# A change to a kernel

A Trainium2 kernel in raw Bass. Each change is traced through the code before it is run; then its result is given, and at the end why.

## The inputs

The reference program's inputs, by name, type and shape:

~~~text
x: float32 [16, 256, 256]
ctx_1024: float32 [16, 256, 256]
mask_Bx1x1xS2_if1: int32 [16, 1, 1, 256]
L0_attn_ln_w: float32 [256]
L0_attn_ln_b: float32 [256]
L0_attn_w_q: float32 [256, 256]
L0_attn_w_kv: float32 [256, 512]
L0_attn_w_o: float32 [256, 256]
L0_attn_theta: float32 []
L0_xattn_Wq: float32 [256, 256]
L0_xattn_bq: float32 [256]
L0_xattn_Wk: float32 [256, 256]
L0_xattn_bk: float32 [256]
L0_xattn_Wv: float32 [256, 256]
L0_xattn_bv: float32 [256]
L0_xattn_Wo: float32 [256, 256]
L0_xattn_bo: float32 [256]
L0_ffn_W1: float32 [8, 512, 256]
L0_ffn_b1: float32 [8, 512]
L0_ffn_W2: float32 [8, 256, 512]
L0_ffn_b2: float32 [8, 256]
L0_ffn_Wg: float32 [8, 256]
L0_ffn_bg: float32 [8]
L1_attn_q_proj_w: float32 [256, 256]
L1_attn_k_proj_w: float32 [256, 256]
L1_attn_v_proj_w: float32 [256, 256]
L1_attn_b_proj_w: float32 [4, 256]
L1_attn_q_conv_w: float32 [256, 4]
L1_attn_k_conv_w: float32 [256, 4]
L1_attn_v_conv_w: float32 [256, 4]
L1_attn_fir_short_w: float32 [4, 64, 3]
L1_attn_fir_long_w: float32 [4, 64, 31]
L1_attn_fg_w1: float32 [256, 448]
L1_attn_fg_b1: float32 [256]
L1_attn_fg_w2: float32 [4, 256]
L1_attn_fg_b2: float32 [4]
L1_attn_logit_temp: float32 [1]
L1_attn_o_norm_w: float32 [64]
L1_attn_o_proj_w: float32 [256, 256]
L1_ffn_w_gate: float32 [704, 256]
L1_ffn_w_up: float32 [704, 256]
L1_ffn_w_down: float32 [256, 704]
~~~

## The kernel

This version passes the check below. Parts that the changes do not touch are left out, as marked.

~~~python
from contextlib import ExitStack
import numpy as np
import concourse.bass as bass
from concourse import mybir
F32 = mybir.dt.float32
BF16 = mybir.dt.bfloat16
I32 = mybir.dt.int32
U32 = mybir.dt.uint32
ALU = mybir.AluOpType
ACT = mybir.ActivationFunctionType
AX = mybir.AxisListType
NB, S, D = 16, 256, 256
P = 128
T = S // P
C = D // P
# ... lines 16 to 26 left out
FH = FF // 2
FCH = 6
BLK = 16
# ... lines 30 to 39 stand in the diff
               ("fgb1", C), ("onorm", 1)):
    COLS[_n] = (sum(w for _, w in COLS.values()), _w)
for _n, _w in (("bq", D), ("bk", D), ("bv", D), ("bo", D), ("bg", E), ("fgb2", 4), ("theta", 1), ("temp", 1)):
# ... lines 43 to 45 left out
LAG = {"a": 0, "b": 0, "c": 1, "d": 1, "e": 2, "f": 2}
# ... lines 47 to 55 left out
ONE = (["e_in"] + E_
       + ["a_norm", "e_res", "a_proj", "e_apply", "f_in", "a_rope", "f_up0", "a_part1", "f_up1", "a_part2", "a_turnq",
          "f_round0", "a_turnk", "f_round1", "f_down", "f_res", "f_apply"]
       + A_[4:] + ["b_in", "b_ctx", "a_res", "a_apply", "b_x", "b_proj"]
# ... lines 60 to 76 stand in the diff
""".split()
assert [n for n in BODY if n[0] in "efab"] == ONE and [n for n in BODY if n[0] in "cd"] == TWO
def freq_base():
# ... lines 80 to 82 left out
class Signal:
    def __init__(self, sem, per, unit=1):
        self.sem, self.per, self.unit, self.raised = sem, per * unit, unit, 0
    @property
    def up(self):
        self.raised += self.unit
        return self.sem, self.unit
    def __call__(self, b, k=None):
        return self.sem, b * self.per + (self.per if k is None else k * self.unit) + 1
# ... lines 92 to 94 left out
        self.at, self.count = {}, [0] * len(banks)
# ... lines 96 to 108 left out
    def filled(self, name, b):
        k, n = self.at[name]
        return self.full_sem[k], (b + LAG[name[0]]) * self.count[k] + n + 2
    def taken(self, name, b):
        k, n = self.at[name]
        return self.drained_sem[k], (b + LAG[name[0]]) * self.count[k] + n + 2
    def full(self, name):
        return self.full_sem[self.at[name][0]], 1
    def drained(self, name):
        return self.drained_sem[self.at[name][0]], 1
def bank_uses():
    u = []
    def at(segment, *uses):
        u.extend((segment, use, bank) for use, bank in uses)
# ... lines 123 to 163 left out
        if e:
            at(f"c_down{e - 1}", (f"c_y{e - 1}", 6 + (e - 1) % 2))
    at("d_in", ("d_xT", 4))
# ... lines 167 to 175 stand in the diff
                at(f"d_two{s}", (f"d_R{s}{par}", 4 + par))
            at(f"d_two{s}", (f"d_Q{s}{par}", 6 + par))
    at("d_scan0", ("d_w", 4), ("d_u0", 5))
# ... lines 179 to 188 left out
def decoder(nc, d, out):
    ctx = ExitStack()
    with ctx:
        def sb(name, shape, dt=F32):
            return ctx.enter_context(nc.sbuf_tensor(name, shape, dt))
        def sem(name):
            return ctx.enter_context(nc.semaphore(name))
        signals = {}
        def signal(name, per, unit=1):
            signals[name] = Signal(sem(name), per, unit)
            return signals[name]
        bank_t = [ctx.enter_context(nc.psum_tensor(f"bank{k}", [P, 512], F32)) for k in range(8)]
        PS = Banks([t[:, :] for t in bank_t], [sem(f"bank{k}_full") for k in range(8)],
                   [sem(f"bank{k}_drained") for k in range(8)], bank_uses())
# ... lines 203 to 220 left out
        d_fg1 = sb("d_fg1", [P, GI, D])
        d_fg2 = sb("d_fg2", [P, C, 4])
        f_wgu = sb("f_wgu", [P, C, 2 * FF])
# ... lines 224 to 230 stand in the diff
        iota8 = sb("iota8", [P, E])
        parts = sb("parts", [P, 3])
        rope_cos = sb("rope_cos", [P, T, HD])
# ... lines 234 to 236 left out
        mask_all = sb("mask_all", [P, T, NB])
# ... lines 238 to 243 left out
        xTf = sb("xTf", [P, C, S])
# ... lines 245 to 266 left out
        region = sb("region", [P, 11 * 1024])
# ... lines 268 to 275 left out
        c_hb = sub(2 * HC, S).rearrange("p (a k) s -> p a k s", a=2)
# ... lines 277 to 284 left out
        combT = sb("combT", [E, S])
        taken_[0] = 0
        cv = sub(6, S)
# ... lines 288 to 293 stand in the diff
        ss = sb("ss", [P, 2, T, DH])
        rn = sb("rn", [P, 2, T, DH])
        qnT, knT, kbT = (sub(C, S) for _ in range(3))
        A_T = sub(8, P).rearrange("p (a u) s -> p a u s", a=2)
        atT = sub(8, P).rearrange("p (a u) s -> p a u s", a=2)
        pre = region[:, 9 * 1024:9 * 1024 + 6 * (3 + S)].rearrange("p (j s) -> p j s", j=6)
# ... lines 300 to 306 left out
        f_hT = flat_pt[:, (T + 1) * FF:(T + 1) * FF + FCH * S].rearrange("p (c s) -> p c s", c=FCH)
# ... lines 308 to 316 left out
        stored = signal("stored", 1, 16)
        LN = {l: (signal(f"{l}_var", 1), signal(f"{l}_rstd", 1)) for l in ("a0", "a", "b", "c", "d", "e", "f")}
        xo = {n: signal(n, 1) for n in ("h_ready", "x2_ready", "x3_ready", "x4_ready", "x5_ready", "x6_ready", "x7_ready")}
        att = {}
        for l in "abe":
            att[l] = {n: signal(f"{l}_{n}", 1) for n in
                      ("p1", "r1", "p2", "p3", "copies") + (("src",) if l != "e" else ("v",)) + (("shift",) if l != "a" else ())}
        c_diff = signal("c_diff", 1)
        c_exp = signal("c_exp", 1)
        c_comb = signal("c_comb_ready", 1)
        d_cv = signal("d_conv_done", 1)
        d_ev = signal("d_tanh_done", 1)
        d_silu = signal("d_silu_done", 1)
        d_sq = signal("d_squares", 2)
# ... lines 331 to 337 stand in the diff
        d_z = signal("d_logits", 1)
        d_ez = signal("d_gate_exp", 1)
        d_ms = signal("d_mean_squares", 1)
        d_mr = signal("d_rms", 1)
        d_on = signal("d_mixed", 1)
# ... lines 343 to 348 stand in the diff
        s_const = sem("constants_made")
        s_setv = sem("vector_set_up")
        s_seta = sem("scalar_set_up")
# ... lines 352 to 357 stand in the diff
            gens = [layers[l](n - LAG[l]) if l in active else absent(n, l) for l in LAG if l in layers]
            gens = [g for g in gens if g is not None]
            heads = [next(g, None) for g in gens]
            while any(h is not None for h in heads):
                i = min((BODY.index(h), k) for k, h in enumerate(heads) if h is not None)[1]
                heads[i] = next(gens[i], None)
        def batches(eng, layers, absent=lambda n, l: None):
            last = max(LAG.values())
            for n in range(NB + last):
                active = [l for l in LAG if 0 <= n - LAG[l] < NB]
                if len(active) < len(LAG):
                    body(n, layers, active, absent)
                elif n == last:
                    with eng.Fori(last, NB) as i:
                        body(i, layers, active, absent)
        @block.sync
        def _(sp):
            for s in signals.values():
                sp.sem_inc(s.sem, 1)
            for k in range(8):
                sp.sem_inc(PS.full_sem[k], 1)
# ... lines 379 to 385 stand in the diff
            mat(a_wv[:, :, :], "a_wv", s_wa)
            mat(a_wo[:, :, :], "a_wo", s_wa)
            sp.dma_start(raw_gu.rearrange("p (a n) -> p a n", n=D),
                         d["f_gu"].rearrange("(a p) n -> p a n", p=P)).then_inc(s_raw, 16)
            sp.dma_start(raw_dn.rearrange("p (a n) -> p a n", n=FF),
                         d["f_dn"].rearrange("(a p) n -> p a n", p=P)).then_inc(s_raw, 16)
            for i, n in enumerate(("b_wq", "b_wk", "b_wv", "b_wo")):
                mat(b_w[:, i], n, s_wb)
            mat(c_wg[:, :, :], "c_wg", s_wc)
            sp.dma_start(c_b2[:, :], d["c_b2"]).then_inc(s_wc, 16)
            for i, n in enumerate(("d_wq", "d_wk", "d_wv", "d_wo")):
# ... lines 397 to 400 left out
            def at(t, b):
                return t[bass.ds(b, 1)].rearrange("o (t p) n -> p (o t) n", p=P)
            def layer_a(b):
                yield "a_norm"
                sp.wait_ge(*xo["x2_ready"](b, 0))
                sp.dma_start(x1[:, :, :], at(d["x"], b)).then_inc(*x_in.up)
                sp.wait_ge(*xo["x3_ready"](b, 0))
                sp.dma_start(ctxf[:, :, :], at(d["ctx"], b)).then_inc(*ctxf_in.up)
            def layer_c(b):
                for e in range(E):
                    yield "c_in" if e < W_SLOTS else f"c_up{e - 1}"
                    slot = e % W_SLOTS
                    if e < W_SLOTS:
                        sp.wait_ge(*xo["x4_ready"](b, 0))
                    else:
                        sp.wait_ge(*PS.filled(f"c_h{e - W_SLOTS}_1", b))
                    sp.dma_start(c_w1[:, slot], d["c_w1"][e].rearrange("(c p) n -> p c n", p=P)).then_inc(*c_w1in[slot].up)
# ... lines 418 to 423 stand in the diff
                sp.dma_start(ctxb[:, :, :], at(d["ctx"], b)).then_inc(*ctxb_in.up)
            def layer_f(b):
# ... lines 426 to 432 stand in the diff
            n = [0]
            def made(ins):
                n[0] += 1
                ins.then_inc(s_const, 1)
                pool.wait_ge(s_const, n[0])
            made(pool.memset(ident[:, :], 0.0))
            made(pool.affine_select(out=ident[:, :], in_=ident[:, :], compare_op=ALU.not_equal, fill=1.0, base=0,
                                    pattern=[[-1, P]], channel_multiplier=1))
            made(pool.tensor_copy(identb[:, :], ident[:, :]))
            made(pool.memset(ones[:, :], 1.0))
            made(pool.affine_select(out=tri[:, :], in_=ones[:, 0:P], compare_op=ALU.is_ge, fill=0.0, base=0,
                                    pattern=[[1, P]], channel_multiplier=-1))
            made(pool.memset(neghalf[:, :], -0.5))
            made(pool.iota(iota8[:, :], pattern=[[1, E]], base=0, channel_multiplier=0, allow_small_or_imprecise_dtypes=True))
            rest = np.float32(NEG)
            for i in range(3):
                part = np.float32(np.uint32(rest.view(np.uint32) & np.uint32(0xFFFF0000)).view(np.float32))
                made(pool.memset(parts[:, i:i + 1], float(part)))
                rest = np.float32(rest - part)
            assert rest == 0
            for t in range(T):
                made(pool.iota(at_.nm[:, 0, t:t + 1], pattern=[[0, 1]], base=P * t, channel_multiplier=1,
                               allow_small_or_imprecise_dtypes=True))
            for i, f in enumerate(freq_base()):
                made(pool.memset(at_.nm[:, 1, i:i + 1], float(f)))
            for a in (at_,):
                made(pool.memset(a.split[:, :, :, :, :], 0.0))
                made(pool.memset(a.split[:, :, 0, :, MASK0:MASK0 + 3], 1.0))
                made(pool.memset(a.split[:, :, 1, :, MAX0:MAX0 + 3], 1.0))
                made(pool.memset(a.v[:, :, :, :], 0.0))
# ... lines 463 to 478 stand in the diff
                pool.tensor_tensor(rstd[g][:, :], ve[g][:, :], neghalf[:, 0:T], ALU.pow).then_inc(*r.up)
            def layer_a(b):
                yield "a_norm"
                rsqrt(b, "a0", "f")
                yield "a_res"
# ... lines 484 to 486 left out
            def layer_c(b):
                yield "c_res"
                rsqrt(b, "c", "b")
            def layer_e(b):
# ... lines 491 to 500 stand in the diff
                                   neghalf[:, 0:8].rearrange("p (t h) -> p t h", t=T), ALU.pow).then_inc(*d_mr.up)
                yield "d_res"
                rsqrt(b, "d", "b")
            def layer_f(b):
                yield "f_res"
                rsqrt(b, "f", "f")
            batches(pool, {"a": layer_a, "c": layer_c, "d": layer_d, "e": layer_e, "f": layer_f})
        @block.tensor
        def _(pe):
            def product(out_ap, pairs):
                for i, (l, r) in enumerate(pairs):
# ... lines 512 to 633 left out
            pe.wait_ge(s_const, CONSTANTS)
# ... lines 635 to 637 left out
            def layer_a(b):
# ... lines 639 to 695 left out
            def layer_c(b):
# ... lines 697 to 741 left out
            def layer_d(b):
# ... lines 743 to 751 left out
                pe.wait_ge(*d_silu(b))
                for i, n in enumerate("qkv"):
                    use = f"d_{n}t"
                    pe.wait_ge(*PS.free(use, b))
                    for t in range(T):
                        for c in range(C):
                            src = vpad[:, c, KL - 1 + t * P:KL - 1 + (t + 1) * P] if n == "v" else cv[:, 2 * i + c, t * P:(t + 1) * P]
                            mm = pe.transpose(PS[use][:, t * D + c * P:t * D + (c + 1) * P], src, ident[:, :])
                    mm.then_inc(*PS.full(use))
                yield "d_chan"
                pe.wait_ge(*d_tok(b))
                turn(b, "d_qT", qn)
                turn(b, "d_kT", kn)
                turn(b, "d_kbT", kb)
# ... lines 766 to 772 stand in the diff
                        pe.wait_ge(*PS.free(f"{name}{par}", b))
                    for u in range(4):
                        t, hp = divmod(u, 2)
                        for par in range(2):
                            use = f"{name}{par}"
                            rows_ = slice(64 * par, 64 * par + 64)
                            mm = pe.matmul(PS[use][:, u * P:(u + 1) * P], lo[rows_, hp, t * P:(t + 1) * P],
# ... lines 780 to 801 stand in the diff
                                mm = pe.matmul(PS[use][:, u * P:(u + 1) * P], TT[:, par, u], P1[:, par, u], start=True, stop=True)
                            mm.then_inc(*PS.full(use))
# ... lines 804 to 810 stand in the diff
                    pe.wait_ge(*PS.taken(f"d_Q{LEVELS - 1}{par}", b))
                hs = [(par, hp, slice(64 * par, 64 * par + 64), slice((2 * hp + par) * DK, (2 * hp + par + 1) * DK))
                      for hp in range(2) for par in range(2)]
                pe.wait_ge(*PS.free("d_w", b))
                for par, hp, half, ch in hs:
                    mm = pe.matmul(PS["d_w"][half, hp * P:(hp + 1) * P], kb[:, 1, ch], TT[:, par, 2 + hp], start=True, stop=True)
                mm.then_inc(*PS.full("d_w"))
                pe.wait_ge(*PS.free("d_u0", b))
                for par, hp, half, ch in hs:
                    mm = pe.matmul(PS["d_u0"][:, ch], TT[:, par, hp], vb[:, 0, ch], start=True, stop=True)
# ... lines 821 to 884 left out
            def layer_e(b):
# ... lines 886 to 898 left out
            def layer_f(b):
# ... lines 900 to 922 left out
                for half in "ab":
                    pe.wait_ge(*PS.taken(f"f_hT{T - 1}{half}", b))
# ... lines 925 to 938 left out
        def _(act):
            for a_ in range(11):
                act.wait_ge(s_setp, 2 + a_)
                act.copy(f_wgu[:, :, a_ * P:(a_ + 1) * P], bank_t[a_ % 2][:, 0:C * P].rearrange("p (c n) -> p c n", c=C)).then_inc(s_seta, 1)
            for j in range(FCH):
                w = min(P, FF - j * P)
                act.wait_ge(s_setp, 13 + j)
                act.copy(f_wd[0:w, j, :], bank_t[(11 + j) % 2][0:w, 0:2 * P]).then_inc(s_seta, 1)
# ... lines 947 to 949 left out
            act.activation(zs[:, 0, 0:1], zs[:, 0, 1:2], ACT.Exp, scale=-1.0).then_inc(s_seta, 1)
# ... lines 951 to 983 left out
            def layer_a(b):
# ... lines 985 to 987 left out
                act.copy(a.v[:, :, :, 0:HD], PS["a_v"].rearrange("p (t h d) -> p t h d", t=T, h=H)).then_inc(*PS.drained("a_v"))
# ... lines 989 to 1027 left out
            def layer_c(b):
# ... lines 1029 to 1035 left out
                act.copy(combT[:, :], PS["c_cT"][0:E, 0:S]).then_inc(*PS.drained("c_cT"))
# ... lines 1037 to 1046 left out
            def layer_d(b):
# ... lines 1048 to 1059 left out
                act.activation(beta[:, :, :], PS["d_b"][:, 0:T * DH].rearrange("p (t h) -> p t h", t=T), ACT.Exp, scale=-1.0)\
                    .then_inc(*PS.drained("d_b"))
                yield "d_silu"
                act.wait_ge(*d_cv(b))
                act.activation(ev[:, :, :], cv[:, :, :], ACT.Tanh).then_inc(*d_ev.up)
                yield "d_token"
                for i, n in enumerate("qk"):
                    act.wait_ge(*PS.filled(f"d_{n}t", b))
                    act.activation(ev[:, 2 * i:2 * i + 2, :], PS[f"d_{n}t"].rearrange("p (c s) -> p c s", c=C), ACT.Square)\
                        .then_inc(*d_sq.up)
                yield "d_chan"
                evac(b, "d_qT", qnT[:, :, :])
                evac(b, "d_kT", knT[:, :, :])
                evac(b, "d_kbT", kbT[:, :, :])
# ... lines 1074 to 1079 stand in the diff
                    .then_inc(*PS.drained("d_w"))
                act.wait_ge(*PS.filled("d_u0", b))
                act.copy(uu[:, 0, :], PS["d_u0"][:, 0:D]).then_inc(*PS.drained("d_u0"))
                yield "d_scan1"
                act.wait_ge(*PS.filled("d_S", b))
                act.copy(Sb[:, :, :], PS["d_S"][:, 0:2 * DK].rearrange("p (h s) -> p h s", h=2)).then_inc(*PS.drained("d_S"))
                yield "d_scan2"
                pairs = lambda x: x[:, 1, :].rearrange("p (hp par d) -> p hp par d", hp=2, par=2)
                for par in range(2):
                    use = f"d_u1{par}"
                    act.wait_ge(*PS.filled(use, b))
                    act.copy(pairs(uu)[:, :, par, :], PS[use][:, 0:2 * DK].rearrange("p (h s) -> p h s", h=2)).then_inc(*PS.drained(use))
                act.wait_ge(*PS.filled("d_o0", b))
                act.copy(dd[:, 0, :], PS["d_o0"][:, 0:D]).then_inc(*PS.drained("d_o0"))
                yield "d_scan3"
                for par in range(2):
                    use = f"d_o1{par}"
                    act.wait_ge(*PS.filled(use, b))
                    act.copy(pairs(dd)[:, :, par, :], PS[use][:, 0:2 * DK].rearrange("p (h s) -> p h s", h=2)).then_inc(*PS.drained(use))
                yield "d_turn"
                act.wait_ge(*PS.filled("d_dT", b))
                act.copy(kbT[:, 0, :], PS["d_dT"][:, 0:S]).then_inc(*d_half.up)
# ... lines 1102 to 1108 left out
                act.activation(zl[:, :, :], zl[:, :, :], ACT.Exp, scale=invtemp[:, 0:1]).then_inc(*d_ez.up)
                yield "d_out"
                evac(b, "d_onT", knT[:, :, :], ACT.Identity, scale=col("onorm"))
            def layer_e(b):
                yield "e_part1"
                act.wait_ge(*ctxb_in(b))
                act.copy(a.v[:, :, :, 0:HD], ctxb[:, :, :].rearrange("p t (h d) -> p t h d", h=H)).then_inc(*att["e"]["v"].up)
# ... lines 1116 to 1130 left out
            def layer_f(b):
                yield "f_in"
                evac(b, "f_xT", xTf[:, :, :])
                for t in range(T):
                    yield f"f_up{t}"
                    for i, half in enumerate("ab"):
                        act.wait_ge(*PS.filled(f"f_g{t}{half}", b))
                        ins = act.activation(f_h[:, t, i * FH:(i + 1) * FH], PS[f"f_g{t}{half}"][:, 0:FH], ACT.Tanh)
                    ins.then_inc(*f_eg.up)
                for t in range(T):
# ... lines 1141 to 1146 left out
                    act.copy(f_hT[0:64, 5, t * P:(t + 1) * P], PS[f"f_hT{t}b"][0:64, 2 * P:3 * P]).then_inc(*PS.drained(f"f_hT{t}b"))
            batches(act, {"a": layer_a, "b": layer_b, "c": layer_c, "d": layer_d, "e": layer_e, "f": layer_f})
        @block.vector
        def _(dve):
# ... lines 1151 to 1156 left out
            def link(g, ins):
                chain[g] += 1
                ins.then_inc(s_chain[g], 1)
                dve.wait_ge(s_chain[g], chain[g])
            def begin(g):
                chain[g] = 0
                dve.sem_clear(s_chain[g])
            def quantise(src, dst, t, step):
                n = src.shape[1]
                blocks = lambda x: x.rearrange("p (k i) -> p k i", i=BLK)
                wide = lambda x: x.unsqueeze(2).to_broadcast([P, n // BLK, BLK])
                sc, rs = f_sc[:, 0, 0:n // BLK], f_sc[:, 1, 0:n // BLK]
                e, m = (x[:, 0:n] for x in t)
                step(dve.tensor_reduce(sc, blocks(src), AX.X, ALU.max, apply_absolute_value=True))
                step(dve.tensor_scalar(sc, sc, 1.0 / 6.0, 1e-12, ALU.mult, ALU.max))
                step(dve.reciprocal(rs, sc))
                step(dve.tensor_scalar(rs, rs, 1.0 - 2.0 ** -24, None, ALU.mult))
                step(dve.tensor_tensor(blocks(e), blocks(src), wide(rs), ALU.mult))
                step(dve.tensor_scalar(m.bitcast(U32), e.bitcast(U32), 0x7F800000, None, ALU.bitwise_and))
                step(dve.tensor_scalar(m, m, 1.0, 1.5 * 2.0 ** 22, ALU.max, ALU.mult))
                step(dve.tensor_tensor(e, e, m, ALU.add))
                step(dve.tensor_tensor(e, e, m, ALU.subtract))
# ... lines 1179 to 1185 stand in the diff
            dve.wait_ge(s_raw, 32)
            raw = raw_gu
            for i in range(4):
                r = raw[:, i * FF:(i + 1) * FF]
                ins = quantise(r, r, (region[:, 0:FF], region[:, FF:2 * FF]), setup)
# ... lines 1191 to 1193 left out
            for i in range(2):
                r = raw2[:, i * FF:(i + 1) * FF]
                ins = quantise(r, r, (region[:, 0:FF], region[:, FF:2 * FF]), setup)
                setup(ins) if i < 1 else ins.then_inc(s_setv, 1)
            dve.wait_ge(s_setv, 4)
            dve.wait_ge(s_const, CONSTANTS)
# ... lines 1200 to 1279 left out
            def shift(b, l, g, a):
# ... lines 1281 to 1283 left out
                for i in range(2):
                    link(g, dve.tensor_copy(m[i], a.nm[:, :, :]))
                    ins = dve.tensor_tensor(a.nm[:, :, :] if i == 0 else m[2], a.nm[:, :, :], m[i], ALU.subtract)
                    link(g, ins) if i == 0 else ins.then_inc(*att[l]["shift"].up)
# ... lines 1288 to 1299 left out
            def layer_a(b):
# ... lines 1301 to 1340 left out
            def layer_b(b):
# ... lines 1342 to 1350 left out
                two = lambda use: PS[use].rearrange("p (t d) -> p t d", t=T)
                dve.wait_ge(*PS.filled("b_k", b))
                dve.tensor_tensor(ks, two("b_k"), wide("bk"), ALU.add).then_inc(*PS.drained("b_k"))
# ... lines 1354 to 1363 left out
                dve.tensor_tensor(qs, two("b_q"), wide("bq"), ALU.add).then_inc(*PS.drained("b_q"))
# ... lines 1365 to 1385 left out
            def layer_c(b):
# ... lines 1387 to 1389 left out
                dve.tensor_tensor(lg[:, :, :], PS["c_gate"][:, 0:T * E].rearrange("p (t e) -> p t e", t=T),
                                  row("bg").unsqueeze(1).to_broadcast([P, T, E]), ALU.add).then_inc(*PS.drained("c_gate"))
# ... lines 1392 to 1400 left out
                dve.tensor_tensor(gw[:, 0, :], top[:, :, 1], top[:, :, 0], ALU.subtract).then_inc(*c_diff.up)
# ... lines 1402 to 1430 left out
            def layer_d(b):
# ... lines 1432 to 1439 left out
                for k in range(3):
                    for j in range(6):
                        if k == 0 and j % 2 == 0:
                            dve.wait_ge(*PS.taken(f"d_{'qkv'[j // 2]}", b))
                        ins = dve.scalar_tensor_tensor(cv[:, j, :], pre[:, j, k:k + S], w[:, j, k:k + 1], cv[:, j, :], ALU.mult, ALU.add)
                    link("b", ins) if k < 2 else ins.then_inc(*d_cv.up)
# ... lines 1446 to 1448 left out
                dve.scalar_tensor_tensor(cv[:, 0:4, :], ev[:, 0:4, :], 1.0, cv[:, 0:4, :], ALU.add, ALU.mult).then_inc(*d_silu.up)
# ... lines 1450 to 1455 left out
                link("b", ins)
# ... lines 1457 to 1461 left out
                yield "d_norm"
                dve.wait_ge(*d_rn(b))
                dve.tensor_tensor(heads_of(kn), bank_heads("d_kt"), per(rn[:, 1]), ALU.mult).then_inc(*PS.drained("d_kt"))
                dve.tensor_tensor(heads_of(qn), bank_heads("d_qt"), per(rn[:, 0]), ALU.mult).then_inc(*PS.drained("d_qt"))
# ... lines 1466 to 1474 stand in the diff
                    dve.wait_ge(*PS.filled(f"d_at{par}", b))
                    dve.tensor_tensor(atT[:, par], units(f"d_at{par}"), tri[:, :].unsqueeze(1).to_broadcast([P, 4, P]), ALU.mult)\
                        .then_inc(*PS.drained(f"d_at{par}"))
                ws = col("firs").rearrange("p (c k) -> p c k", c=C)
                wl = col("firl").rearrange("p (c k) -> p c k", c=C)
                def fir(dst, w_, K, k):
                    for c in range(C):
                        x = vpad[:, c, KL - K + k:KL - K + k + S]
# ... lines 1483 to 1488 left out
                def filters(i, n):
                    for k in range(i * len(taps) // n, (i + 1) * len(taps) // n):
                        ins = fir(*taps[k])
                        if k == len(taps) - 1:
                            ins.then_inc(*d_fir.up)
                        else:
# ... lines 1495 to 1535 stand in the diff
                yield "d_turn"
                dve.wait_ge(*d_half(b))
                dve.tensor_tensor(sums[:, 2, :], kbT[:, 0, :], PS["d_dT"][:, S:2 * S], ALU.add).then_inc(*PS.drained("d_dT"))
                yield "d_logit"
                dve.wait_ge(*PS.filled("d_lg", b))
                dve.tensor_tensor(zl[:, :, :], PS["d_lg"][:, 0:T * 4].rearrange("p (t e) -> p t e", t=T),
                                  row("fgb2").unsqueeze(1).to_broadcast([P, T, 4]), ALU.add).then_inc(*PS.drained("d_lg"))
                dve.wait_ge(*PS.taken("d_lg", b))
                link("b", dve.tensor_reduce(zs[:, 0, :], zl[:, :, :], AX.X, ALU.max))
                four = lambda x: x.unsqueeze(2).to_broadcast([P, T, 4])
                dve.tensor_tensor(zl[:, :, :], zl[:, :, :], four(zs[:, 0, :]), ALU.subtract).then_inc(*d_z.up)
# ... lines 1547 to 1581 left out
            def layer_e(b):
# ... lines 1583 to 1606 left out
            def layer_f(b):
# ... lines 1608 to 1610 left out
                step = lambda ins: link("f", ins)
                flat2 = lambda x: x[:, :, :].rearrange("p t d -> p (t d)")
                quantise(flat2(x6), flat2(yf), (flat2(yf), f_m), step).then_inc(*f_xq.up)
                for t in range(T):
                    yield f"f_up{t}"
                    dve.wait_ge(*f_eg(b, t + 1))
                    for i, half in enumerate("ab"):
                        h = f_h[:, t, i * FH:(i + 1) * FH]
                        dve.scalar_tensor_tensor(h, h, 1.0, PS[f"f_g{t}{half}"][:, 0:FH], ALU.add, ALU.mult)\
                            .then_inc(*PS.drained(f"f_g{t}{half}"))
                    for i, half in enumerate("ab"):
                        dve.wait_ge(*PS.filled(f"f_u{t}{half}", b))
                        dve.wait_ge(*PS.taken(f"f_g{t}{half}", b))
                        h = f_h[:, t, i * FH:(i + 1) * FH]
                        dve.tensor_tensor(h, h, PS[f"f_u{t}{half}"][:, 0:FH], ALU.mult).then_inc(*PS.drained(f"f_u{t}{half}"))
                for t in range(T):
                    yield f"f_round{t}"
                    for half in "ab":
                        dve.wait_ge(*PS.taken(f"f_u{t}{half}", b))
                    if t:
                        dve.wait_ge(*f_hq(b, t))
                    quantise(f_h[:, t, :], f_h[:, t, :], (f_h[:, t, :], f_m), step).then_inc(*f_hq.up)
# ... lines 1633 to 1680 left out
~~~

## The check

Each version is built for the chip and then run in the instruction-level simulator with its race detector on. The run must end, and the outputs must be finite and agree with the reference within bounds. A version can fail by a data race, a semaphore race, a deadlock, NaN or inf, wrong values, a read of memory that it has not written, or a refusal by the build. The simulator fills memory that was never written with NaN and refuses most reads of bytes that still belong to an earlier tile.

## Change 1, to the kernel above

~~~diff
--- before.py
+++ after.py
@@ -30,10 +30,13 @@
 EPS = 1e-5
 NEG = -4.0e9
 LEVELS = 7
+BASE = 4
+BB = 1 << BASE
+NBK = P // BB
 PT_SLOTS = 8
 W_SLOTS = 2
 CONSTANTS_MASK = 7
-CONSTANTS = 54
+CONSTANTS = 54 - 4 * (LEVELS - 2) + 2
 SETUP_V = 6
 COLS, ROWS = {}, {}
 for _n, _w in (("ln_w", C), ("ln_b", C), ("conv", 6 * 4), ("firs", C * KS), ("firl", C * KL), ("b1", E * HC),
@@ -60,17 +63,17 @@
        + attention_segments("b", True) + ["b_res", "b_apply"])
 TWO = (["c_in", "c_gate", "c_comb"] + [n for e in range(E + 1) for n in [f"c_up{e}"][:E - e] + [f"c_down{e - 1}"][:e]]
        + ["c_res", "c_apply"]
-       + ["d_in", "d_proj", "d_conv", "d_silu", "d_token", "d_norm", "d_chan", "d_gram", "d_grams"]
-       + ["d_fir0", "d_pairs"] + [f"d_{n}{s}" for s in range(1, LEVELS) for n in ("one", "fir", "two")]
+       + ["d_in", "d_proj", "d_conv", "d_silu", "d_token", "d_norm", "d_chan", "d_gram", "d_blocks", "d_grams"]
+       + ["d_fir0", "d_place", "d_fir1", "d_fir2", "d_fir3"] + [f"d_{n}{s}" for s in range(BASE, LEVELS) for n in ("one", "fir", "two")]
        + ["d_sums", "d_scan0", "d_scan1", "d_scan2", "d_scan3", "d_turn", "d_gate", "d_gated", "d_logit", "d_weight", "d_mix", "d_ms",
           "d_out", "d_res", "d_apply"])
 BODY = """
 c_in c_gate c_comb e_in e_part1 c_up0 e_part2 c_up1 c_down0 e_turnq c_up2 e_turnk c_down1 c_up3 c_down2 e_max0 c_up4
 c_down3 e_max1 c_up5 e_max2 c_down4 c_up6 c_down5 e_max3 c_up7 e_shift e_again c_down6 e_score0 c_down7 c_res e_score1
 e_weigh0 e_score2 e_weigh1 e_score3 e_weigh2 e_weigh3 c_apply d_in e_out a_norm d_proj e_res a_proj e_apply f_in
-a_rope d_conv f_up0 a_part1 d_silu f_up1 a_part2 d_token a_turnq f_round0 d_norm a_turnk d_chan d_gram f_round1
-d_grams f_down d_fir0 d_pairs d_one1 f_res f_apply a_score0 d_fir1 d_two1 a_score1 a_weigh0 a_score2 d_one2 a_weigh1
-d_fir2 d_two2 a_score3 d_one3 a_weigh2 a_weigh3 d_fir3 d_two3 a_out b_in d_one4 d_fir4 b_ctx a_res d_two4 a_apply
+a_rope d_conv f_up0 a_part1 d_silu f_up1 a_part2 d_token a_turnq f_round0 d_norm a_turnk d_chan d_gram d_blocks f_round1
+d_grams f_down d_fir0 f_res f_apply d_place a_score0 d_fir1 a_score1 a_weigh0 a_score2 a_weigh1
+d_fir2 a_score3 a_weigh2 a_weigh3 d_fir3 a_out b_in d_one4 d_fir4 b_ctx a_res d_two4 a_apply
 d_one5 d_fir5 b_x b_proj d_two5 b_part1 d_one6 b_part2 d_fir6 b_turnq d_two6 b_turnk d_sums d_scan0 d_scan1 b_max0
 d_scan2 b_max1 d_scan3 b_max2 d_turn d_gate b_max3 d_gated b_shift b_again d_logit d_weight d_mix b_score0 b_score1
 b_weigh0 b_score2 b_weigh1 d_ms b_score3 b_weigh2 b_weigh3 d_out b_out d_res b_res b_apply d_apply
@@ -167,9 +170,9 @@
     at("d_proj", ("d_q", 5), ("d_k", 6), ("d_v", 7), ("d_b", 4))
     at("d_token", ("d_qt", 5), ("d_kt", 6), ("d_vt", 7))
     at("d_chan", ("d_qT", 4), ("d_kT", 5), ("d_kbT", 6))
-    at("d_gram", ("d_AT0", 7), ("d_AT1", 4), ("d_A0", 5), ("d_A1", 6))
+    at("d_gram", ("d_AT0", 7), ("d_AT1", 4))
     at("d_grams", ("d_at0", 7), ("d_at1", 4))
-    for s in range(1, LEVELS):
+    for s in range(BASE, LEVELS):
         at(f"d_one{s}", (f"d_P{s}0", 4), (f"d_P{s}1", 5))
         for par in range(2):
             if s < LEVELS - 1:
@@ -224,7 +227,8 @@
         f_wd = sb("f_wd", [P, FCH, D])
         ident = sb("ident", [P, P])
         identb = sb("identb", [P, P], BF16)
-        lev_mask = sb("lev_mask", [P, LEVELS, P])
+        lev_mask = sb("lev_mask", [P, LEVELS - 1 - BASE, P])
+        eye = sb("eye", [P // 2, BB, BB])
         tri = sb("tri", [P, P])
         ones = sb("ones", [P, S])
         neghalf = sb("neghalf", [P, 16])
@@ -288,6 +292,10 @@
         ev = sub(6, S)
         vpad = sb("vpad", [P, C, KL - 1 + S])
         Tm, TT, P1 = (region[:, i * 1024:(i + 1) * 1024].rearrange("p (a u s) -> p a u s", a=2, u=4) for i in range(3))
+        low = region[0:P // 2, 2048:3072]
+        blkX, blkT, blkU = (low[:, i * 256:(i + 1) * 256].rearrange("p (r c) -> p r c", r=BB) for i in range(3))
+        blkT2 = low[:, 256:768]
+        blk_tmp = low[:, 768:832]
         sums = region[:, 2048:2048 + 3 * S].rearrange("p (a s) -> p a s", a=3)
         fshort, flong, qn, kn, kb, vb, vt, uu, dd = (sub(2, S) for _ in range(9))
         beta = sb("beta", [P, T, DH])
@@ -331,7 +339,12 @@
         d_ss = signal("d_square_sums", 1)
         d_rn = signal("d_norms", 1)
         d_tok = signal("d_tokens_ready", 1)
-        d_T0 = signal("d_inverse_begun", 1)
+        d_gram_out = signal("d_gram_stored", 1, 16)
+        d_blocks_in = signal("d_blocks_in", NBK, 16)
+        d_blocks_inv = signal("d_blocks_inverted", 1)
+        d_inv_out = signal("d_blocks_stored", 2, 16)
+        d_zero = signal("d_inverse_zeroed", 1)
+        d_T0 = signal("d_inverse_begun", NBK, 16)
         d_fir = signal("d_fir_ready", 1)
         d_sum2 = signal("d_filter_sums", 1)
         d_half = signal("d_half_turned", 1)
@@ -343,6 +356,8 @@
         f_xq = signal("f_x_quantised", 1)
         f_eg = signal("f_gate_tanh", T)
         f_hq = signal("f_h_quantised", T)
+        gram_dram = nc.dram_tensor("gram_scratch", (P, 8, P), F32).ap()
+        inv_dram = nc.dram_tensor("inverse_scratch", (NBK, 2, 8, BB * BB), F32).ap()
         s_par = sem("params_in")
         s_wa, s_wb, s_wc, s_wd, s_wf = (sem(f"weights_{l}_in") for l in "abcdf")
         s_raw = sem("raw_in")
@@ -352,6 +367,7 @@
         s_setp = sem("tensor_set_up")
         s_chain = {g: sem(f"vector_chain_{g}") for g in "fb"}
         s_setchain = sem("setup_chain")
+        s_blocks = sem("blocks_step")
         primed = sem("primed")
         block = ctx.enter_context(nc.Block())
         def body(n, layers, active, absent):
@@ -379,7 +395,7 @@
                 sp.sem_inc(PS.drained_sem[k], 1)
             sp.dma_start(cols[:, :], d["cols"]).then_inc(s_par, 16)
             sp.dma_start(rows[:, :], d["rows"].to_broadcast([P, NROWS])).then_inc(s_par, 16)
-            sp.dma_start(lev_mask[0:NB, 0:4, :].rearrange("p a b -> p (a b)")[:, 0:S].bitcast(I32), d["mask"]).then_inc(s_par, 16)
+            sp.dma_start(lev_mask[0:NB, :, :].rearrange("p a b -> p (a b)")[:, 0:S].bitcast(I32), d["mask"]).then_inc(s_par, 16)
             def mat(dst, name, s):
                 sp.dma_start(dst, d[name].rearrange("(c p) n -> p c n", p=P)).then_inc(s, 16)
             mat(a_wqk[:, :, :], "a_wqk", s_wa)
@@ -418,6 +434,26 @@
                     if e >= W_SLOTS:
                         sp.wait_ge(*PS.filled(f"c_y{e - W_SLOTS}", b))
                     sp.dma_start(c_w2[:, slot], d["c_w2"][e].rearrange("(c p) n -> p c n", p=P)).then_inc(*c_w2in[slot].up)
+            def layer_d(b):
+                yield "d_blocks"
+                for par in range(2):
+                    sp.wait_ge(*PS.taken(f"d_AT{par}", b))
+                sp.dma_start(gram_dram.rearrange("p u c -> p (u c)"), A_T[:, :, :, :].rearrange("p a u s -> p (a u s)"))\
+                    .then_inc(*d_gram_out.up)
+                sp.wait_ge(*d_gram_out(b))
+                for k in range(NBK):
+                    r = slice(BB * k, BB * k + BB)
+                    sp.dma_start(blkX[8 * k:8 * k + 8, :, :], gram_dram[r, :, r].rearrange("r u c -> u r c")).then_inc(*d_blocks_in.up)
+                yield "d_place"
+                sp.wait_ge(*d_blocks_inv(b))
+                for m in range(2):
+                    sp.dma_start(inv_dram[:, m], blkT2[:, m * 256:(m + 1) * 256]).then_inc(*d_inv_out.up)
+                sp.wait_ge(*d_zero(b))
+                sp.wait_ge(*d_inv_out(b))
+                both = region[:, 0:2048].rearrange("p (m s) -> p m s", s=P)
+                for k in range(NBK):
+                    r = slice(BB * k, BB * k + BB)
+                    sp.dma_start(both[r, :, r], inv_dram[k].rearrange("m u (r c) -> r (m u) c", c=BB)).then_inc(*d_T0.up)
             def layer_e(b):
                 yield "e_in"
                 sp.wait_ge(*xo["x6_ready"](b, 0))
@@ -426,7 +462,7 @@
                 yield "f_apply"
                 sp.wait_ge(*xo["x7_ready"](b))
                 sp.dma_start(at(out, b), x7[:, :, :]).then_inc(*stored.up)
-            batches(sp, {"a": layer_a, "c": layer_c, "e": layer_e, "f": layer_f})
+            batches(sp, {"a": layer_a, "c": layer_c, "d": layer_d, "e": layer_e, "f": layer_f})
             sp.wait_ge(*stored(NB - 1))
         @block.gpsimd
         def _(pool):
@@ -463,16 +499,24 @@
                 made(pool.memset(a.v[:, :, :, HD:HD + 1], 1.0))
             made(pool.memset(vpad[:, :, 0:KL - 1], 0.0))
             pool.wait_ge(s_setp, 1)
-            for l in range(LEVELS):
+            for l in range(BASE, LEVELS - 1):
                 s = 1 << l
-                m = lev_mask[:, l, :].rearrange("p (n r) -> p n r", r=2 * s)
+                m = lev_mask[:, l - BASE, :].rearrange("p (n r) -> p n r", r=2 * s)
                 made(pool.memset(m, 0.0))
                 made(pool.memset(m[:, :, 0:s], 1.0))
                 made(pool.affine_select(out=m, in_=m, compare_op=ALU.is_ge, fill=0.0, base=-s,
                                         pattern=[[-2 * s, P // (2 * s)], [0, 2 * s]], channel_multiplier=1))
                 made(pool.affine_select(out=m, in_=m, compare_op=ALU.is_ge, fill=0.0, base=2 * s - 1,
                                         pattern=[[2 * s, P // (2 * s)], [0, 2 * s]], channel_multiplier=-1))
+            made(pool.memset(eye[:, :, :], 0.0))
+            made(pool.affine_select(out=eye[:, :, :], in_=eye[:, :, :], compare_op=ALU.not_equal, fill=1.0, base=0,
+                                    pattern=[[1, BB], [-1, BB]], channel_multiplier=0))
             assert n[0] == CONSTANTS, n[0]
+            done = [0]
+            def link(ins):
+                done[0] += 1
+                ins.then_inc(s_blocks, 1)
+                pool.wait_ge(s_blocks, done[0])
             def rsqrt(b, l, g):
                 var, r = LN[l]
                 pool.wait_ge(*var(b))
@@ -491,10 +535,23 @@
                 yield "e_res"
                 rsqrt(b, "e", "f")
             def layer_d(b):
+                done[0] = 0
+                pool.sem_clear(s_blocks)
                 yield "d_norm"
                 pool.wait_ge(*d_ss(b))
                 pool.tensor_tensor(rn[:, :, :, :], ss[:, :, :, :],
                                    neghalf[:, 0:16].rearrange("p (a t h) -> p a t h", a=2, t=T), ALU.pow).then_inc(*d_rn.up)
+                yield "d_blocks"
+                step = lambda ins: link(ins)
+                step(pool.tensor_copy(blkT, eye[:, :, :]))
+                pool.wait_ge(*d_blocks_in(b))
+                for j in range(BB - 1):
+                    n_, m_ = BB - 1 - j, j + 1
+                    tmp = blk_tmp[:, 0:n_ * m_].rearrange("p (n m) -> p n m", n=n_)
+                    step(pool.tensor_tensor(tmp, blkX[:, j, j + 1:].unsqueeze(2).to_broadcast([P // 2, n_, m_]),
+                                            blkT[:, j, 0:m_].unsqueeze(1).to_broadcast([P // 2, n_, m_]), ALU.mult))
+                    step(pool.tensor_tensor(blkT[:, j + 1:, 0:m_], blkT[:, j + 1:, 0:m_], tmp, ALU.subtract))
+                pool.tensor_copy(blkU, blkT.rearrange("p r c -> p c r")).then_inc(*d_blocks_inv.up)
                 yield "d_out"
                 pool.wait_ge(*d_ms(b))
                 pool.tensor_tensor(rn[:, 0, :, :], ss[:, 0, :, :],
@@ -766,7 +823,7 @@
                 yield "d_gram"
                 for n in ("d_qT", "d_kT", "d_kbT"):
                     pe.wait_ge(*PS.taken(n, b))
-                for name, lo, r in (("d_AT", knT, kbT), ("d_A", kbT, knT), ("d_at", knT, qnT)):
+                for name, lo, r in (("d_AT", knT, kbT), ("d_at", knT, qnT)):
                     if name == "d_at":
                         yield "d_grams"
                     for par in range(2):
@@ -780,22 +837,28 @@
                                            r[rows_, hp, t * P:(t + 1) * P], start=True, stop=True)
                             if u == 3:
                                 mm.then_inc(*PS.full(use))
-                for s in range(1, LEVELS):
+                lo_, hi_ = slice(0, 64), slice(64, P)
+                for s in range(BASE, LEVELS):
+                    last = s == LEVELS - 1
                     yield f"d_one{s}"
                     for par in range(2):
                         use = f"d_P{s}{par}"
-                        if s == 1:
+                        if s == BASE:
                             pe.wait_ge(*d_T0(b))
                         else:
                             pe.wait_ge(*PS.taken(f"d_Q{s - 1}{par}", b))
                         pe.wait_ge(*PS.free(use, b))
                         for u in range(4):
-                            mm = pe.matmul(PS[use][:, u * P:(u + 1) * P], A_T[:, par, u], Tm[:, par, u], start=True, stop=True)
+                            if last:
+                                mm = pe.matmul(PS[use][hi_, u * 64:(u + 1) * 64], A_T[lo_, par, u, hi_], Tm[lo_, par, u, lo_],
+                                               start=True, stop=True)
+                            else:
+                                mm = pe.matmul(PS[use][:, u * P:(u + 1) * P], A_T[:, par, u], Tm[:, par, u], start=True, stop=True)
                         mm.then_inc(*PS.full(use))
                     yield f"d_two{s}"
                     for par in range(2):
                         pe.wait_ge(*PS.taken(f"d_P{s}{par}", b))
-                        if s < LEVELS - 1:
+                        if not last:
                             use = f"d_R{s}{par}"
                             pe.wait_ge(*PS.free(use, b))
                             for u in range(4):
@@ -804,7 +867,11 @@
                         use = f"d_Q{s}{par}"
                         pe.wait_ge(*PS.free(use, b))
                         for u in range(4):
-                            mm = pe.matmul(PS[use][:, u * P:(u + 1) * P], P1[:, par, u], TT[:, par, u], start=True, stop=True)
+                            if last:
+                                mm = pe.matmul(PS[use][lo_, u * 64:(u + 1) * 64], P1[hi_, par, u, lo_], TT[hi_, par, u, hi_],
+                                               start=True, stop=True)
+                            else:
+                                mm = pe.matmul(PS[use][:, u * P:(u + 1) * P], P1[:, par, u], TT[:, par, u], start=True, stop=True)
                         mm.then_inc(*PS.full(use))
                 yield "d_scan0"
                 for par in range(2):
@@ -1074,6 +1141,18 @@
                 yield "d_gram"
                 for par in range(2):
                     evac(b, f"d_AT{par}", A_T[:, par], c=4)
+                lo_, hi_ = slice(0, 64), slice(64, P)
+                half = lambda use, rows_: PS[use][rows_, 0:256].rearrange("p (u s) -> p u s", u=4)
+                yield f"d_one{LEVELS - 1}"
+                for par in range(2):
+                    use = f"d_P{LEVELS - 1}{par}"
+                    act.wait_ge(*PS.filled(use, b))
+                    act.copy(P1[hi_, par, :, lo_], half(use, hi_)).then_inc(*PS.drained(use))
+                yield f"d_two{LEVELS - 1}"
+                for par in range(2):
+                    use = f"d_Q{LEVELS - 1}{par}"
+                    act.wait_ge(*PS.filled(use, b))
+                    act.activation(TT[lo_, par, :, hi_], half(use, lo_), ACT.Copy, scale=-1.0).then_inc(*PS.drained(use))
                 yield "d_scan0"
                 act.wait_ge(*PS.filled("d_w", b))
                 act.activation(wTn[:, :, :], PS["d_w"][:, 0:2 * P].rearrange("p (h s) -> p h s", h=2), ACT.Copy, scale=-1.0)\
@@ -1179,7 +1258,7 @@
                 return dve.tensor_tensor(blocks(dst), blocks(e), wide(sc), ALU.mult)
             dve.wait_ge(s_par, 48)
             dve.wait_ge(s_const, CONSTANTS_MASK)
-            mask_in = lev_mask[0:NB, 0:4, :].rearrange("p a b -> p (a b)")[:, 0:S].bitcast(I32)
+            mask_in = lev_mask[0:NB, :, :].rearrange("p a b -> p (a b)")[:, 0:S].bitcast(I32)
             dve.tensor_scalar(vb[0:NB, 0, :], mask_in, 0.0, None, ALU.not_equal).then_inc(s_setv, 1)
             dve.wait_ge(s_setp, 1)
             dve.tensor_copy(mask_all[:, :, :], bank_t[7][:, 0:T * NB].rearrange("p (t n) -> p t n", t=T)).then_inc(s_setv, 1)
@@ -1466,9 +1545,7 @@
                 dve.wait_ge(*PS.taken("d_kt", b))
                 dve.tensor_tensor(heads_of(kb), heads_of(kn), per(beta[:, :, :]), ALU.mult).then_inc(*d_tok.up)
                 yield "d_gram"
-                eight = ident[:, :].unsqueeze(1).to_broadcast([P, 8, P])
-                dve.tensor_copy(Tm[:, :, :, :].rearrange("p a u s -> p (a u) s"), eight)
-                link("b", dve.tensor_copy(TT[:, :, :, :].rearrange("p a u s -> p (a u) s"), eight))
+                dve.memset(region[:, 0:2048], 0.0).then_inc(*d_zero.up)
                 yield "d_grams"
                 units = lambda use: PS[use].rearrange("p (u s) -> p u s", u=4)
                 for par in range(2):
@@ -1495,41 +1572,32 @@
                             link("b", ins)
                 yield "d_fir0"
                 filters(0, LEVELS)
-                yield "d_pairs"
-                two = lambda x: x.rearrange("p u (j two) -> p u j two", two=2)
-                below = ident[:, :].rearrange("p (j two) -> p j two", two=2)
-                for par in range(2):
-                    for k, (x, use) in enumerate(((units(f"d_A{par}"), "d_A"), (A_T[:, par], "d_AT"))):
-                        dve.wait_ge(*(PS.filled if k == 0 else PS.taken)(f"{use}{par}", b))
-                        ins = dve.tensor_tensor(P1[:, par, :, 64 * k:64 * k + 64], two(x)[:, :, :, k],
-                                                below[:, :, 1 - k].unsqueeze(1).to_broadcast([P, 4, P // 2]), ALU.mult)
-                        if k == 0:
-                            ins.then_inc(*PS.drained(f"{use}{par}"))
-                link("b", ins)
-                for par in range(2):
-                    dve.wait_ge(*PS.taken(f"d_A{par}", b))
-                    for k, m in enumerate((Tm, TT)):
-                        ins = dve.tensor_tensor(two(m[:, par])[:, :, :, k], two(m[:, par])[:, :, :, k], P1[:, par, :, 64 * k:64 * k + 64],
-                                                ALU.subtract)
-                ins.then_inc(*d_T0.up)
-                for s in range(1, LEVELS):
-                    yield f"d_one{s}"
-                    for par in range(2):
-                        dve.wait_ge(*PS.filled(f"d_P{s}{par}", b))
-                        dve.tensor_tensor(P1[:, par], units(f"d_P{s}{par}"), lev_mask[:, s, :].unsqueeze(1).to_broadcast([P, 4, P]),
-                                          ALU.mult).then_inc(*PS.drained(f"d_P{s}{par}"))
+                for k in range(1, BASE):
+                    yield f"d_fir{k}"
+                    filters(k, LEVELS)
+                for s in range(BASE, LEVELS):
+                    last = s == LEVELS - 1
+                    if not last:
+                        yield f"d_one{s}"
+                        for par in range(2):
+                            dve.wait_ge(*PS.filled(f"d_P{s}{par}", b))
+                            dve.tensor_tensor(P1[:, par], units(f"d_P{s}{par}"),
+                                              lev_mask[:, s - BASE, :].unsqueeze(1).to_broadcast([P, 4, P]), ALU.mult)\
+                                .then_inc(*PS.drained(f"d_P{s}{par}"))
                     yield f"d_fir{s}"
                     filters(s, LEVELS)
+                    if last:
+                        continue
                     yield f"d_two{s}"
                     for par in range(2):
                         for n, m in (("R", Tm), ("Q", TT)):
-                            if n == "R" and s == LEVELS - 1:
-                                continue
                             use = f"d_{n}{s}{par}"
                             dve.wait_ge(*PS.filled(use, b))
                             dve.tensor_tensor(m[:, par], m[:, par], units(use), ALU.subtract).then_inc(*PS.drained(use))
                 yield "d_sums"
                 dve.wait_ge(*d_fir(b))
+                for par in range(2):
+                    dve.wait_ge(*PS.filled(f"d_Q{LEVELS - 1}{par}", b))
                 for i, x in enumerate((fshort, flong)):
                     ins = dve.tensor_tensor(sums[:, i, :], x[:, 0, :], x[:, 1, :], ALU.add)
                 ins.then_inc(*d_sum2.up)
~~~

### Trace

1. The hunks in order.
- Constants: BASE=4, BB=16, NBK=8, and CONSTANTS = 54-20+2 = 36.
- TWO/BODY: adds d_blocks and d_place; drops d_pairs and one/two 1..3.
- Bank uses: d_A0 and d_A1 leave banks 5 and 6; levels run 4..6.
- SBUF: lev_mask becomes [P,2,P]; adds eye [64,16,16] and blkX/blkT/blkU/blkT2/blk_tmp in region[0:64, 2048:3072].
- Signals: d_gram_out, d_blocks_in, d_blocks_inv, d_inv_out, d_zero; d_T0 is now 8x16. Two DRAM scratches and s_blocks.
- SP: mask slice, and layer_d with gather and placement DMAs.
- Pool: two masks, eye, 16x16 inversion.
- PE: d_A dropped, levels 4..6, half-size level 6.
- ACT: level 6 evacuations.
- DVE: memset instead of identity, pairs removed, level 6 removed, waits on d_Q6 before sums.

2. Constants. Pool formerly made 7 levels x 4 = 28 of 54, leaving 26. Now 2 x 4 + 2 for eye + 26 = 36, which matches the assertion. CONSTANTS_MASK = 7 still covers ident through iota8. The mask load needs S = 256 columns, and 2 x 128 = 256 fits exactly. Pool overwrites it after `pool.wait_ge(s_setp, 1)`, and the PE output of that step comes from the mask.

3. Segment order. In BODY the e/f/a/b names keep their sequence. The d names read d_gram, d_blocks, d_grams, d_fir0, d_place, d_fir1, d_fir2, d_fir3, d_one4, d_fir4, d_two4 and so on to d_two6, d_sums, as in TWO. DVE calls filters(0..6, 7), so every tap is issued.

4. Where does the block storage lie? The definition of `sub` is left out. The sub sizes after `taken_[0] = 0` sum to 1536+1536+4608+1536+1024+1024 = 11264 = 11*1024, and `pre` at 9216 would meet A_T. This suggests cv = 0:1536 and ev = 1536:3072, so the scratch would overlay ev[2:6]. Pool's first write, blkT at 2304:2560, follows `pool.wait_ge(*d_ss(b))`, raised by DVE after the squares. The exact ss lines are left out. The SP write of blkX follows taken d_AT, which follows d_tok, the q/k transposes and the grams, all after DVE's d_token work. On the printed lines the writes are ordered.

5. Gather. A_T[i, j] is kb_j.kn_i, since d_AT = knT.T @ kbT. The store is [128, 1024] and the SP waits d_gram_out = 16b+17. Then k=0: blkX[0:8] takes gram_dram[0:16, :, 0:16] as (8,16,16); k=3: partitions 24:32 and rows 48:64; k=7: 56:64 and 112:128. Pool waits 128b+129, the full sum of eight DMAs plus the priming 1. The Trainium skill says only the full count proves landing, and this is the full count.

6. Inversion. For j=0: n_=15, m_=1, rows 1..15 lose L[i,0]*T[0,0], with L[i,0] at blkX[:,0,i]. For j=7: 8x8 = 64 products, exactly blk_tmp's 64. For j=14: 1x15. Each step increments s_blocks and waits, 1+30 = 31 values. Could the clear race? The 31st step is waited on by Pool, and the final transpose copy raises another signal, so `pool.sem_clear(s_blocks)` meets no pending increment. blkU = T transposed, read after the linked subtract.

7. Store. `inv_dram[:, m]` is (8,8,256) and the source is [64,256]. Both hold 16384 elements, and row 8k+u corresponds to (k,u). Does the DMA builder accept unequal ranks? No printed line settles it, and the Trainium skill does not say. The element order is right, and the SBUF side steps partitions only in dim 0. A residual risk remains.

8. Placement. SP waits d_zero(b) and d_inv_out = 32b+33. The views both[16k:16k+16, :, same] and the rearranged source are (16,16,16); m and u merge because 8*256 = 2048. Index m=0 lands in Tm, m=1 in TT. Off-diagonal blocks are the memset zeros. PE waits d_T0 = 128b+129. A_T, written by ACT, reaches PE through SP's wait on taken d_AT. DVE writes P1 over the scratch only after filled d_P4, after d_T0, after d_inv_out. That closes.

9. DRAM reuse. gram_dram is rewritten for b+1 after SP has waited d_blocks_inv(b), which follows Pool's wait on the gathers. inv_dram for b+1 is written after taken d_AT(b+1), which PE reaches only past d_T0(b). Both are ordered.

10. Level algebra. P = A @ T masked with lev_mask index 0 at s=4 (16 to 32) and 1 at s=5 (32 to 64). Level 6: P = A[hi,lo] @ T[lo,lo], output on partitions 64:128, 4x64 = 256 columns. ACT puts it in P1[hi, lo]. Q = P1.T @ TT[hi,hi], which is (T22 P21).T, placed negated in TT[lo,hi], formerly zero. This equals the old subtraction. lhsT and rhs share their partitions in both products. Start=True matmuls clear bits only and nothing accumulates.

11. Level 6 hazards. Does ACT overwrite P1 while PE reads it for R5/Q5? ACT waits filled d_P6, issued after those matmuls, and the Trainium skill (TensorE page) states that matmuls complete in program order. PE then waits taken d_P6 before Q6 and taken d_Q6 before d_scan0. The sums overlay P1 at 2048:2816, and DVE now waits filled d_Q6 for both par, so PE has finished reading P1. Could the row tiles collide in a bank? P6 uses banks 4/5 and Q6 banks 6/7, and each is guarded by PS.free.

12. DVE memset. It covers the 0:2048 that the two identity copies covered, in the same segment, and raises d_zero. The removed waits on d_A went with d_A itself. The removed taken-d_AT wait is carried by SP.

13. Deadlock. SP at d_blocks needs ACT's d_gram, earlier in BODY. Pool d_blocks needs SP's gathers in the same segment, and these do not need Pool d_blocks. SP d_place needs Pool d_blocks and DVE d_gram, both earlier. SP f_apply lies between and needs DVE f_apply, which waits on nothing from d_place. There is no cycle. The new semaphores number six; the total cannot be formed from the printed lines.

14. Pool legality: all operands are SBUF, starting at partition 0. The eye select writes 1 where i-j = 0. SBUF falls by 2560 bytes for lev_mask and grows by 1024 for eye.

15. Weighing. No fault follows from the printed lines. The riskiest access is the placement DMA over the zeroed Tm/TT, closed by `sp.wait_ge(*d_zero(b))` and PE's wait on the full d_T0. The leading doubt is the unequal DMA ranks of step 7, then the hidden region lines. The forecast is a pass.

Verdict before the run: it passes the check (chance of passing: 79 in 100).

### Result

The version passed the check.

## Why change 1 passed

A near version failed with a data race:

~~~text
RaceCondition: Single-core race (core 0)
WRITE(region) without proper synchronization with prior op READ(region) which is PE instruction #15175, but this WRITE is only synchronized with PE instructions through #15166.
Prior Instruction I-5597 :  PE Matmult wait:S[bank6_drained]>=251 out=[dt.float32@bank6_set:[[512, 64], [1, 64]]] in=[dt.float32@region_set+721984:[[11264, 64], [1, 64]], dt.float32@region_set+722944:[[11264, 64], [1, 64]]] start_tensor_calc=True stop_tensor_calc=True tile_size=(64, 64) tile_position=(64, 0) 
[cut]
~~~

From that version to this one:

~~~diff
--- before.py
+++ after.py
@@ -1597,4 +1597,6 @@
                 yield "d_sums"
                 dve.wait_ge(*d_fir(b))
+                for par in range(2):
+                    dve.wait_ge(*PS.filled(f"d_Q{LEVELS - 1}{par}", b))
                 for i, x in enumerate((fshort, flong)):
                     ins = dve.tensor_tensor(sums[:, i, :], x[:, 0, :], x[:, 1, :], ALU.add)
~~~

`sums` is `region` columns 2048 to 2816 and P1 is 2048 to 3072, so DVE's additions in `d_sums` overwrite P1, which the d_Q6 products read.

In the kernel before the change, DVE evacuated the last level itself: it waited `PS.filled` for each d_Q6 bank before its subtraction. The change moves that evacuation to ACT and lets DVE `continue` past it. DVE's `d_fir` wait covers its own filters, not the d_Q6 products.

The two added waits on `PS.filled(f"d_Q{LEVELS - 1}{par}", b)` restore the order. Each count is raised by the last matmul into its bank, and the Trainium skill's TensorE page says matmuls complete in program order.

The near version lacks only those waits. Its message names a PE read: tile (64, 64), output bank6, offsets 721984 and 722944. Subtracting 64 × 11264 = 720896 leaves 1088, which is TT[hi, 0, 0, hi], and 2048, which is P1[hi, 0, 0, lo]. That fits the u = 0 matmul of d_Q60. The writer is not printed; it is likely the first `sums` addition, ordered only through PE #15166, before #15175.

The deciding rule, that an overwrite by another engine must be synchronized with the last reader, comes from the message.

On a chip. No chip run of this version is shown, and a pass in the simulator leaves that open.

The trace in hindsight. The forecast was right. Step 11 decided it: it names the overlay of `sums` on P1 at 2048:2816 and closes it with the `filled` waits for both par values. Step 4 inferred the placement of `cv` and `ev` from left-out lines; the offsets in the near version's message confirm the region's row of 11264 elements and the places of TT and P1, not those of `cv` and `ev`. Step 7 left open whether the DMA of unequal ranks builds, and step 13 left open the semaphore total; the pass settles both for this build.

To carry over. When an evacuation moves from one engine to another, list the `filled` waits that the first engine loses, and check each of its later writes that overlays the operands of those matmuls.
